# A change to a kernel

A Trainium2 kernel in raw Bass for eight cores. Each change is traced through the code before it is run; then its result is given, and at the end why.

## The inputs

From the reference program:

~~~python
kernel_name = 'mk_cond_seq_d1_seqx_r2_7b0f0c'
~~~

The reference program's inputs, by name, type and shape, before any split over the cores:

~~~text
x: float32 [2, 2048, 512]
cond_1024: float32 [2, 512]
L0_cond_ln1_w: float32 [512]
L0_cond_ln1_b: float32 [512]
L0_cond_ln2_w: float32 [512]
L0_cond_ln2_b: float32 [512]
L0_cond_ada_w: float32 [512, 3072]
L0_cond_ada_b: float32 [3072]
L0_cond_qkv_w: float32 [512, 1536]
L0_cond_qkv_b: float32 [1536]
L0_cond_proj_w: float32 [512, 512]
L0_cond_proj_b: float32 [512]
L0_cond_fc1_w: float32 [512, 2048]
L0_cond_fc1_b: float32 [2048]
L0_cond_fc2_w: float32 [2048, 512]
L0_cond_fc2_b: float32 [512]
~~~

## The kernel

This version passes the check below. Parts that the changes do not touch are left out, as marked.

~~~python
from contextlib import ExitStack
import numpy as np
import concourse.bass as bass
from concourse import mybir
F32 = mybir.dt.float32
F32R = mybir.dt.float32r
ALU = mybir.AluOpType
ACT = mybir.ActivationFunctionType
AX_X = mybir.AxisListType.X
NCORES = 8
P = 128
B, L, D = 2, 2048, 512
H, HD = 16, 32
FF = 4 * D
LN_EPS = 1e-5
KT = D // P
FT = FF // P
PER_ROW = NCORES // B
CH = L // PER_ROW
NCH = L // CH
TT = CH // P
HG = P // HD
NG = H // HG
NKT = L // P
SCALE = 1.0 / float(np.sqrt(np.float32(HD)))
NADA = 6
STACK = 3 * HD
PIECES = 3 * HG
C_COND, C_LN1W, C_LN1B, C_LN2W, C_LN2B = 0, 4, 8, 12, 16
C_ADAB = 20
C_QKVB = C_ADAB + NADA * KT
C_FC1B = C_QKVB + 3 * KT
N_COLS = C_FC1B + FT
OUT = []
# ... lines 35 to 43 left out
OUT.remove(("k", NCH - 1, 0))
OUT.insert(OUT.index(("v", NCH - 2, TT - 1)), ("k", NCH - 1, 0))
U = {item: u for u, item in enumerate(OUT)}
FIRST = [U[("k", c, 0)] for c in range(NCH)] + [len(OUT)]
KQ = [item for item in OUT if item[0] in "kq"]
NBANK = 3
NST = 4
FOUR_BANKS = 8
def slot(u):
    return u % (NBANK + 1) if u < FOUR_BANKS else u % NBANK
def turns_before(u):
    return [w for w in range(u) if slot(w) == slot(u)]
MXQ = HG * TT
MX = MXQ * NCH
AHEAD = 8
TURN_AT = NKT - 2
MX_COUNTS = (HG,) * TURN_AT + (2, AHEAD - 2)
RING = 4
LAG = 2
PAIRS, QUADS = NKT // 2, NKT // 4
LAST = NG - 1
EARLY = 4
def split_terms(a_hi, a_lo, b_hi, b_lo):
    return ((a_hi, b_hi), (a_hi, b_lo), (a_lo, b_hi))
def max_use(s, k):
    return (MX + 1) * s + k
def turn_use(s):
    return (MX + 1) * s + MX
MX_INSIDE = ((0,) * 11 + (2,), (2,) * 6 + (1, 1, 2, 1, 1, 2), (2,) * 13, (0, 0, 4, 4, 4, 4, 8))
def maxima_in_phase1(u):
    counts = [n for chunk in MX_INSIDE for n in chunk]
    at = sum(counts[:u])
    return [(m // MX, m % MX) for m in range(at, at + counts[u])]
HEADS = range(HG)
LAST_PAIRS = (0, 2, 4, 5)
LAST_PAIR_AT = {0: 4, 2: 8, 4: 12, 5: 16}
FIRST_DIRECT = 2
def paired(s, p):
    return s < LAST or p in LAST_PAIRS
def maxima_in_step(s, kt):
    if kt < TURN_AT:
        return [(s + 1, k) for k in range(AHEAD + sum(MX_COUNTS[:kt]), AHEAD + sum(MX_COUNTS[:kt + 1]))] if s + 1 < NG else []
    return [(s + 2, k) for k in range(sum(MX_COUNTS[TURN_AT:kt]), sum(MX_COUNTS[TURN_AT:kt + 1]))] if s + 2 < NG else []
def tile_at(c, pos):
    return pos - 2 if c == 0 else pos
def sum_units(s):
    return [(p, p % 2 == 1) for p in range(PAIRS)]
SUMS_AT = {p: 2 * p + 4 for p in range(PAIRS)}
DEN_AT, RECIP_AT, NORM_AT = 3, 6, 10
def pair_slot(s, p):
    return p % 4 if s < LAST else LAST_PAIRS.index(p)
def all_summed(s):
    return QUADS * (s + 1) if s < LAST else QUADS * LAST + 1
def overlay(nc, ctx, name, *layouts):
    made, size = {}, 0
    for layout in layouts:
        with ExitStack() as trial:
            for n, shape, dt in layout:
                made[n] = trial.enter_context(nc.sbuf_tensor(n, shape, dt))
        size = max(size, sum(int(np.prod(shape[1:])) for _, shape, _ in layout))
    ctx.enter_context(nc.sbuf_tensor(f"{name}_space", [P, size], F32))
    return made
def build(nc, ins, out):
    with ExitStack() as ctx:
        def sb(name, shape, dt=F32):
            return ctx.enter_context(nc.sbuf_tensor(name, shape, dt))
        def sem(name):
            return ctx.enter_context(nc.semaphore(name))
        k_dram = nc.dram_tensor("k_dram", [NG, NCH, P, 2, CH], F32)
        q_dram = nc.dram_tensor("q_dram", [NG, P, 2, CH], F32)
        rec_dram = nc.dram_tensor("rec_dram", [HG, CH], F32)
# ... lines 115 to 132 left out
        W = [P, KT, D]
# ... lines 134 to 139 left out
        r |= overlay(nc, ctx, "stack_b", [("ks1", full, F32R)],
                     [("wk_lo", W, F32R), ("wk_hi", W, F32R), ("wq_lo", W, F32R), ("wq_hi", W, F32R)],
                     [("wk_sp", [P, 2, KT, D], F32), ("ada2", W, F32), ("ada3", W, F32)],
                     [(f"w2_raw{n}", W, F32) for n in range(4)], [(f"w2_lo{n}", W, F32R) for n in range(4)])
        r |= overlay(nc, ctx, "values", [("vs", [P, NKT, D], F32)], [(f"w2_hi{n}", W, F32R) for n in range(4)])
        r |= overlay(nc, ctx, "query_stacks", [(f"qs{n}", [STACK + 1, HG, CH], F32R) for n in range(3)],
                     [("xm0", [P, D], F32), ("xm1", [P, D], F32), ("h32m0", W[:2] + [P], F32), ("h32m1", W[:2] + [P], F32),
# ... lines 147 to 167 left out
        st, part = [r[f"st{n}"] for n in range(NST)], r["part"]
        prob, pair = [r[f"prob{n}"] for n in range(RING)], [r[f"pair{n}"] for n in range(4)]
        aT, a_hi, a_lo, rec = r["aT"], r["a_hi"], r["a_lo"], r["rec"]
        wp_raw, wp_hi, wp_lo, xres, bp_bc, b2_bc = r["wp_raw"], r["wp_hi"], r["wp_lo"], r["xres"], r["bp_bc"], rec
# ... lines 172 to 176 left out
        bank = [ctx.enter_context(nc.psum_tensor(f"bank{n}", [P, CH], F32)) for n in range(8)]
# ... lines 178 to 197 left out
        w1_loaded = [sem(f"w1_loaded{n}") for n in range(4)]
        w2_loaded = [sem(f"w2_loaded{n}") for n in range(4)]
        out_stored = sem("out_stored")
        zeroed, pick_zeroed, consts_set, ident_done, ones_set = sem("zeroed"), sem("pick_zeroed"), sem("consts_set"), sem("ident_done"), sem("ones_set")
        expc_done, den_done, rden_done, silu_done, rep_done, pick_done = (sem(f"{n}_done") for n in ("expc", "den", "rden", "silu", "rep", "pick"))
        part_full, part_done, col_full, col_done = sem("part_full"), sem("part_done"), sem("col_full"), sem("col_done")
        mod_tmp, mod_done = sem("mod_tmp"), sem("mod_done")
        wk_hi_done, wk_lo_done, w_hi_done, w_lo_done = (sem(n) for n in ("wk_hi_done", "wk_lo_done", "w_hi_done", "w_lo_done"))
        b_rep_done, qkv_b_done = sem("b_rep_done"), sem("qkv_b_done")
        stats_done, mv_done, eps_done, rstd_done = sem("stats_done"), sem("mv_done"), sem("eps_done"), sem("rstd_done")
        xn_done, turned, hT_hi_done, hT_done = sem("xn_done"), sem("turned"), sem("hT_hi_done"), sem("hT_done")
        out_full, hi_done = sem("out_full"), sem("hi_done")
        out_free = [sem(f"out_free{n}") for n in range(NBANK + 1)]
        mx_full, mx_free, m16_done = sem("mx_full"), sem("mx_free"), sem("m16_done")
        s_full, exp_done, values_done, sums_done = sem("s_full"), sem("exp_done"), sem("values_done"), sem("sums_done")
        pool_pairs = sem("pool_pairs")
        o_copied, den_copied, rec_done, norm_done = sem("o_copied"), sem("den_copied"), sem("rec_done"), sem("norm_done")
        den_spread, rec_stored, rec_loaded, den_turned, rec_spread, rec_turned = sem("den_spread"), sem("rec_stored"), sem("rec_loaded"), sem("den_turned"), sem("rec_spread"), sem("rec_turned")
        wp_gated, wp_hi_done, wp_lo_done, res_biased = sem("wp_gated"), sem("wp_hi_done"), sem("wp_lo_done"), sem("res_biased")
        w1_hi_done, w1_lo_done = sem("w1_hi_done"), sem("w1_lo_done")
        w2_gated, w2_hi_done, w2_lo_done = sem("w2_gated"), sem("w2_hi_done"), sem("w2_lo_done")
        a_hi_done, a_hi_tiles, a_lo_done = sem("a_hi_done"), sem("a_hi_tiles"), sem("a_lo_done")
        proj_full, x1_done, xm_done, xm_turned, h32m_done = sem("proj_full"), sem("x1_done"), sem("xm_done"), sem("xm_turned"), sem("h32m_done")
        h2_hi_done, h2_done, f_full, g32_done, g_hi_done, g_done = (sem(n) for n in ("h2_hi_done", "h2_done", "f_full", "g32_done", "g_hi_done", "g_done"))
        fc2_done, acc_full, b2_gated, x1_biased, out_done = (sem(n) for n in ("fc2_done", "acc_full", "b2_gated", "x1_biased", "out_done"))
        def freed(u):
            return out_free[slot(u)], len(turns_before(u)) + 1
        def stored(n):
            kind, c, g = KQ[n]
            if (kind, c, g) == ("k", NCH - 1, 0):
                return k_loaded[0][c], 16 * PIECES
            return (k_stored[g], 16 * (c + 1)) if kind == "k" else (q_stored[g], 16)
        def score_bank(n):
            m = n - HG * NKT * LAST
            return ring_ps[n % NBANK] if m < 0 else (ring_ps + mx_ps)[m % (2 * NBANK)]
        def f_bank(f):
            return bank[f - 2] if 2 <= f < EARLY else f_ps[f % 2]
        def last_in_bank(f):
            return f - EARLY if f < EARLY + 2 else f - 2
        def turn_bank(n):
            return tr_first[n] if n < TT else tr_ps[n % 2]
        def pair_added(s, p, j):
            before = sum(paired(a, b) for a in range(NG) for b in range(PAIRS) if (a, b) < (s, p))
            return pool_pairs, HG * before + j + 1
        def add_pair(engine, s, p, j):
            n = PAIRS * s + pair_slot(s, p) if s == LAST else PAIRS * s + p
            if j == 0 and n >= 4:
                engine.wait_ge(sums_done, (n - 4) // 2 + 1)
            engine.wait_ge(exp_done, HG * (NKT * s + 2 * p + 1) + j + 1)
            engine.tensor_tensor(pair[pair_slot(s, p)][:, j, :], prob[2 * p % RING][:, j, :], prob[(2 * p + 1) % RING][:, j, :],
                                 ALU.add).then_inc(pool_pairs, 1)
        x_v = ins["x"].rearrange("(t p) d -> p t d", p=P)
        out_v = out.rearrange("(t p) d -> p t d", p=P)
        block = ctx.enter_context(nc.Block())
        @block.sync
        def _(sp):
            def load_x(h):
                if h >= 2:
                    sp.wait_ge(xn_done, 2 * h - 2)
                sp.dma_start(x_in[h % 2][:, :, :], x_v[:, 2 * h:2 * h + 2, :]).then_inc(x_loaded[h % 2], 16)
            def load_ada(n):
                sp.dma_start(ada[n][:, :, :], ins["ada_w"][n].rearrange("(k p) n -> p k n", p=P)).then_inc(ada_loaded[n], 16)
            def load_wk(n):
                half = slice(2 * n, 2 * n + 2)
                sp.dma_start(w_raw[0][:, half, :], ins["qkv_w"].rearrange("(k p) n -> p k n", p=P)[:, half, D:2 * D]).then_inc(wk_loaded[n], 16)
            def stage_out(n, u):
                kind, c, g = KQ[n]
                sp.wait_ge(*freed(u))
                dst = k_dram[g, c, :, :, :] if kind == "k" else q_dram[g, :, :, :]
                sp.dma_start(dst, st[n % NST][:, :, :].bitcast(F32)).then_inc(stored(n)[0], 16)
            def stack_k(n, u):
                _, c, g = KQ[n]
                sp.wait_ge(hi_done, n + 1)
                for at, half in enumerate((0, 0, 1)):
                    if half:
                        sp.wait_ge(*freed(u))
                    for j in range(HG):
                        sp.dma_start(ks[g][at * HD:(at + 1) * HD, j, c * CH:(c + 1) * CH].bitcast(F32),
                                     st[n % NST][j * HD:(j + 1) * HD, half, :].bitcast(F32)).then_inc(k_loaded[g][c], 16)
            def load_k(g, c):
                sp.wait_ge(k_stored[g], 16 * (c + 1))
                for at, half in enumerate((0, 0, 1)):
                    sp.dma_start(ks[g % 2][at * HD:(at + 1) * HD, :, c * CH:(c + 1) * CH].bitcast(F32),
                                 k_dram[g, c, :, half, :].rearrange("(j p) t -> p j t", p=HD)).then_inc(k_loaded[g][c], 16)
            def load_q(g):
                sp.wait_ge(q_stored[g], 16)
                for at, half in enumerate((0, 1, 0)):
                    sp.dma_start(qs[g % 3][at * HD:(at + 1) * HD, :, :].bitcast(F32),
                                 q_dram[g, :, half, :].rearrange("(j p) t -> p j t", p=HD)).then_inc(q_loaded[g], 16)
            def store_max(s):
                sp.wait_ge(mx_free, turn_use(s) + 1)
                sp.dma_start(qs[s % 3][STACK:STACK + 1, :, :].bitcast(F32).rearrange("o j (q p) -> o (j q) p", p=P),
                             mrow[:, :].bitcast(F32)).then_inc(m_loaded[s], 16)
            def invert(s):
                sp.wait_ge(den_copied, s + 1)
                sp.dma_start(den_flat[:, :], rec[0:P:HD, :].rearrange("j (r q) -> j r q", r=HD)).then_inc(den_spread, 16)
                sp.wait_ge(rec_done, s + 1)
                sp.dma_start(rec_dram[:, :].rearrange("j (r q) -> (j r) q", r=HD), rec_flat[:, :]).then_inc(rec_stored, 16)
                sp.wait_ge(rec_stored, 16 * (s + 1))
                sp.dma_start(rec[:, :], rec_dram[:, None, :].to_broadcast([HG, HD, CH])).then_inc(rec_loaded, 16)
# ... lines 298 to 363 left out
            def load_w1(n):
                sp.dma_start(w1_raw[n][:, :, :], ins["fc1_w"].rearrange("(k p) n -> p k n", p=P)[:, :, n * D:(n + 1) * D]).then_inc(w1_loaded[n], 16)
            def load_w2(n):
                sp.dma_start(w2_raw[n][:, :, :], ins["fc2_w"].rearrange("(f p) n -> p f n", p=P)[:, 4 * n:4 * n + 4, :]).then_inc(w2_loaded[n], 16)
# ... lines 368 to 371 left out
            sp.wait_ge(values_done, NKT * NG)
            sp.wait_ge(*pair_added(LAST, LAST_PAIRS[-1], HG - 1))
            for n in range(1, 4):
                load_w1(n)
# ... lines 376 to 382 left out
            sp.wait_ge(out_stored, 16 * TT)
        @block.gpsimd
        def _(pool):
            nc.gpsimd.memset(ident[:, :], 0.0).then_inc(zeroed, 1)
            nc.gpsimd.memset(minus_half[:, :], -0.5).then_inc(consts_set, 1)
            pool.wait_ge(zeroed, 1)
            nc.gpsimd.affine_select(out=ident[:, :], in_=ident[:, :], compare_op=ALU.not_equal, fill=1.0, base=0,
                                    pattern=[[-1, P]], channel_multiplier=1).then_inc(ident_done, 1)
            nc.gpsimd.memset(ones[:, :], 1.0).then_inc(consts_set, 1)
            def rstds(n, slot):
                pool.wait_ge(eps_done, n + 1)
                nc.gpsimd.tensor_tensor(rstd[:, slot:slot + 1], var_eps[:, slot:slot + 1], minus_half[:, :], ALU.pow).then_inc(rstd_done, 1)
            pool.wait_ge(consts_set, 1)
            for n in range(NKT):
                rstds(n, n % TT)
            for s in range(NG):
                for p in range(PAIRS):
                    if paired(s, p):
                        for j in range(HG):
                            add_pair(pool, s, p, j)
            for k in range(TT):
                rstds(NKT + k, k)
        @block.tensor
        def _(pe):
            def row_parts(dst, vec, mat, sem_):
                for k in range(KT):
                    last = nc.tensor.matmul(dst[k * HD:(k + 1) * HD, :], vec[:, k, :], mat[:, k, :], start=True, stop=True)
                last.then_inc(sem_, 1)
            def partials(dst, n, sem_):
                pe.wait_ge(ada_loaded[n], 16)
                row_parts(dst, silu_rep, ada[n], sem_)
            def columns(dst, n, sem_):
                for m in range(KT):
                    last = nc.tensor.matmul(dst[:, m:m + 1], part[:, n % 2, m * P:(m + 1) * P], pick4[:, 0:1], start=True, stop=True)
                last.then_inc(sem_, 1)
            def transposes(n):
                pe.wait_ge(xn_done, n + 1)
                if n >= TT:
                    pe.wait_ge(hT_done, n - 1)
                for j in range(KT):
                    last = nc.tensor.transpose(turn_bank(n)[:, j, :], xn[n % 2][:, j * P:(j + 1) * P], ident[:, :])
                last.then_inc(turned, 1)
            def maximum(s, k):
# ... lines 426 to 428 left out
                if j == 0 and q == 0:
                    pe.wait_ge(k_loaded[s][c], 16 * PIECES if (s, c) == (0, NCH - 1) else 48)
                n = max_use(s, k)
                if n >= NBANK:
                    pe.wait_ge(mx_free, n - NBANK + 1)
                elif n == 1:
                    pe.wait_ge(qkv_b_done, 3)
                elif n == 2:
                    pe.wait_ge(*freed(FOUR_BANKS - 1))
                nc.tensor.matmul(mx_ps[n % NBANK][:, :], qs[s % 3][0:STACK, j, q * P:(q + 1) * P],
                                 ks[s % 2][0:STACK, j, c * CH:(c + 1) * CH], start=True, stop=True).then_inc(mx_full, 1)
            def turn_max(s):
                n = turn_use(s)
                pe.wait_ge(m16_done, s + 1)
                pe.wait_ge(mx_free, n - NBANK + 1)
                nc.tensor.transpose(mx_ps[n % NBANK][0:MXQ, 0:P], m16[:, :], ident[:, :]).then_inc(mx_full, 1)
            def output(u, halfway=None):
# ... lines 446 to 449 left out
                if kind == "part":
                    if i > 2:
                        pe.wait_ge(out_full, u)
                    partials(dst, i, out_full)
                elif kind == "sum":
                    pe.wait_ge(*freed(U[("part", c, i)]))
                    if i in (2, 5):
# ... lines 457 to 459 left out
                else:
                    if u == FIRST[c]:
                        pe.wait_ge(hT_done, TT * (c + 1))
                    if c == 0 and (kind, i) in (("q", 0), ("v", 0)):
                        pe.wait_ge(w_lo_done, "kqv".index(kind))
                    w = "kqv".index(kind)
                    inner = maxima_in_phase1(u)
# ... lines 467 to 491 left out
            def early_ada(at, n):
                if at >= 1:
                    pe.wait_ge(part_done, at)
                partials(mx_ps[0], n, part_full)
            def early_bias(at, n):
                pe.wait_ge(part_done, at)
                pe.wait_ge(b_rep_done, 1)
                if n >= 1:
                    pe.wait_ge(w_loaded[n], 16)
                row_parts(mx_ps[0], mod_b_rep, w_raw[n], part_full)
            def early_columns(at):
                pe.wait_ge(part_done, at + 1)
                if at in (1, 2):
                    pe.wait_ge(col_done, at)
                elif at >= 3:
                    pe.wait_ge(qkv_b_done, at - 2)
                columns(mx_ps[1], at, col_full)
            def keep_busy(count):
                for _ in range(count):
                    nc.tensor.matmul(ring_ps[0][:, 0:P], ident[:, :], ident[:, :], start=True, stop=True)
# ... lines 512 to 525 left out
            def first_terms(u, k):
                f = slice(u * P, (u + 1) * P)
                for n, (lhs, rhs) in enumerate(split_terms(w_hi[0][:, k, f], w_lo[0][:, k, f], hT_hi[0][:, k, :], hT_lo[0][:, k, :])):
                    last = nc.tensor.matmul(ring_ps[u][:, :], lhs, rhs, start=(k == 0 and n == 0), stop=(k == KT - 1 and n == 2))
                if k == KT - 1:
                    last.then_inc(out_full, 1)
# ... lines 532 to 541 left out
            for u, (kind, c, i) in enumerate(OUT):
                if u >= 2:
                    output(u, halfway=(lambda u=u: early_columns(u)) if u <= 4 else None)
                if u in (2, 3):
                    early_bias(u + 1, u - 1)
# ... lines 547 to 550 left out
            def score(s, kt, j):
                n = HG * (NKT * s + kt) + j
                m = n - HG * NKT * LAST
                if m >= 2 * NBANK:
                    pe.wait_ge(exp_done, n - 2 * NBANK + 1)
                elif m >= NBANK:
                    pe.wait_ge(mx_free, turn_use(LAST) + 1)
                elif n < NBANK:
                    for u in range(len(OUT) - NBANK, len(OUT)):
                        if u % NBANK == n:
                            pe.wait_ge(*freed(u))
                else:
                    pe.wait_ge(exp_done, n - NBANK + 1)
                nc.tensor.matmul(score_bank(n)[:, :], ks[s % 2][:, j, kt * P:(kt + 1) * P], qs[s % 3][:, j, :],
                                 start=True, stop=True).then_inc(s_full, 1)
            def values(s, kt):
                if kt == 0 and s >= 1:
                    pe.wait_ge(o_copied, s)
                pe.wait_ge(exp_done, HG * (NKT * s + kt + 1))
                for j in range(HG):
                    f = slice(s * P + j * HD, s * P + (j + 1) * HD)
                    last = nc.tensor.matmul(o_ps[j * HD:(j + 1) * HD, :], vs[:, kt, f], prob[kt % RING][:, j, :],
                                            start=(kt == 0), stop=(kt == NKT - 1))
                last.then_inc(values_done, 1)
            def key_sums(s, p, ends):
                if p == 0 and s >= 1:
                    pe.wait_ge(den_copied, s)
                pe.wait_ge(*pair_added(s, p, HG - 1))
                for j in range(HG):
                    last = nc.tensor.matmul(den_ps[j * HD:(j + 1) * HD, :], ones[:, :], pair[pair_slot(s, p)][:, j, :],
                                            start=(s < LAST and p == 0), stop=(s < LAST and (p, ends) == sum_units(s)[-1]))
                if ends:
                    last.then_inc(sums_done, 1)
            def direct_sums(kt):
                if kt == FIRST_DIRECT:
                    pe.wait_ge(den_copied, LAST)
                for j in range(HG):
                    last = nc.tensor.matmul(den_ps[j * HD:(j + 1) * HD, :], ones[:, :], prob[kt % RING][:, j, :],
                                            start=(kt == FIRST_DIRECT), stop=(kt == NKT - 1))
                if kt == NKT - 1:
                    last.then_inc(sums_done, 1)
            def values_last(kt):
                pe.wait_ge(exp_done, HG * (NKT * LAST + kt + 1))
                if not paired(LAST, kt // 2):
                    direct_sums(kt)
                values(LAST, kt)
            def narrow(s, kt):
                if kt < LAG and s >= 1:
                    values(s - 1, NKT - 2)
                    values(s - 1, NKT - 1)
                for n in (kt - 2, kt - 1):
                    if n >= 0 and s == LAST:
                        values_last(n)
                    elif n >= 0:
                        values(s, n)
                for p in range(PAIRS):
                    if s < LAST and SUMS_AT[p] == kt:
                        key_sums(s, p, p % 2 == 1)
                    if s >= 1 and SUMS_AT[p] == NKT + kt:
                        key_sums(s - 1, p, p % 2 == 1)
                    if s == LAST and p in LAST_PAIRS and LAST_PAIR_AT[p] == kt:
                        key_sums(s, p, False)
            def proj(k, g):
                tok = slice(k * P, (k + 1) * P)
                for n, (lhs, rhs) in enumerate(split_terms(a_hi[:, g, tok], a_lo[:, g, tok], wp_hi[:, g, :], wp_lo[:, g, :])):
                    last = nc.tensor.matmul(proj_ps[k][:, :], lhs, rhs, start=(g == 0 and n == 0), stop=(g == LAST and n == 2))
                return last
            for s in range(NG):
                pe.wait_ge(m_loaded[s], 16)
                if s == 1:
                    pe.wait_ge(ones_copied, 16)
                if s == 0:
                    pe.wait_ge(ones_set, 32)
                    pe.wait_ge(consts_set, 2)
                for kt in range(NKT):
                    todo = maxima_in_step(s, kt)
                    turning = s + 1 < NG and kt == TURN_AT
                    for j in range(HG):
                        part_j = todo[len(todo) * j // HG:len(todo) * (j + 1) // HG] if not turning else todo if j == HG - 1 else []
                        behind = turning or kt % 2 == 0 and j in (1, 2)
                        if not behind:
# ... lines 632 to 643 left out
            def turn_den():
                pe.wait_ge(den_copied, NG)
                for q in range(TT):
                    last = nc.tensor.transpose(den_turn[:, q, :], rec[:, q * P:(q + 1) * P], ident[:, :])
                last.then_inc(den_turned, 1)
            def turn_rec():
                pe.wait_ge(rec_spread, 1)
                for q in range(TT):
                    last = nc.tensor.transpose(rec_ps[:, q * P:(q + 1) * P], rec[:, q * P:(q + 1) * P], ident[:, :])
                last.then_inc(rec_turned, 1)
            def proj_last(k):
                pe.wait_ge(a_lo_done, LAST + k + 1)
                proj(k, LAST).then_inc(proj_full, 1)
            def turn_m(k):
                pe.wait_ge(xm_done, k + 1)
                if k == 0:
                    pe.wait_ge(o_copied, NG)
                if k >= 2:
                    pe.wait_ge(h32m_done, k - 1)
                for j in range(KT):
                    last = nc.tensor.transpose(tr_ps[k % 2][:, j, :], xm[k % 2][:, j * P:(j + 1) * P], ident[:, :])
                last.then_inc(xm_turned, 1)
            values_last(NKT - 2)
            key_sums(LAST, LAST_PAIRS[-1], False)
            values_last(NKT - 1)
            def fc1(f, half=None):
                if half is None:
                    if f % 4 == 0:
                        pe.wait_ge(w1_lo_done, f // 4 + 1)
                    pe.wait_ge(g32_done, last_in_bank(f) + 1)
                    tok = slice(0, CH)
                else:
                    tok = slice(half * CH // 2, (half + 1) * CH // 2)
                n, at = f // 4, slice(f % 4 * P, (f % 4 + 1) * P)
                for k in range(KT):
                    for m, (lhs, rhs) in enumerate(split_terms(w1_hi[n][:, k, at], w1_lo[n][:, k, at], h2_hi[:, k, tok], h2_lo[:, k, tok])):
                        last = nc.tensor.matmul(f_bank(f)[:, tok], lhs, rhs, start=(k == 0 and m == 0), stop=(k == KT - 1 and m == 2))
                if half != 0:
                    last.then_inc(f_full, 1)
# ... lines 683 to 697 left out
            def early_fc1(f):
                if f == 0:
                    pe.wait_ge(w1_lo_done, 1)
                    pe.wait_ge(norm_done, LAST + TT)
                    pe.wait_ge(h2_done, 2)
                if f >= 2:
                    pe.wait_ge(x1_done, f - 1)
                fc1(f, 0)
# ... lines 706 to 740 left out
        def _(act):
            def upper_h(n):
                c, tok = n // TT, slice(n % TT * P, (n % TT + 1) * P)
                act.wait_ge(turned, n + 1)
                if n % TT == 0 and c >= 1:
                    act.wait_ge(out_full, max(FIRST[c - 1], 1))
                nc.scalar.activation(hT_hi[c % 2][:, :, tok], turn_bank(n)[:, :, :], ACT.Copy).then_inc(hT_hi_done, 1)
            def copy_part(at):
                act.wait_ge(part_full, at + 1)
                if at >= 2:
                    act.wait_ge(col_full, at - 1)
                nc.scalar.activation(part[:, at % 2, :], mx_ps[0][:, :], ACT.Copy).then_inc(part_done, 1)
            act.wait_ge(cols_loaded, 16)
            nc.scalar.activation(expc[:, :], cols[:, C_COND:C_COND + KT], ACT.Exp, scale=-1.0).then_inc(expc_done, 1)
            def upper(n):
                act.wait_ge(w_loaded[n], 16)
                act.wait_ge(mod_done, 1)
                for k in range(KT):
                    nc.scalar.activation(w_hi[n][:, k, :], w_raw[n][:, k, :], ACT.Identity, scale=mod_w[:, 0, k:k + 1]).then_inc(w_hi_done, 1)
            def upper_k():
                act.wait_ge(mod_done, 1)
                for k in range(KT):
                    act.wait_ge(wk_loaded[k // 2], 16)
                    nc.scalar.activation(w_hi[0][:, k, :], w_raw[0][:, k, :], ACT.Identity, scale=mod_w[:, 0, k:k + 1]).then_inc(wk_hi_done, 1)
# ... lines 765 to 773 left out
            for u, (kind, c, i) in enumerate(OUT):
                src = out_ps[slot(u)]
                if kind in "kq":
                    n = KQ.index((kind, c, i))
                    act.wait_ge(out_full, u + 1)
                    if n >= NST:
                        act.wait_ge(*stored(n - NST))
                    act.wait_ge(qkv_b_done, 1 if kind == "k" else 2)
                    at = (KT if kind == "k" else 0) + i
                    nc.scalar.activation(st[n % NST][:, 0, :], src[:, :], ACT.Identity, bias=qkv_b[:, at:at + 1]).then_inc(hi_done, 1)
# ... lines 784 to 798 left out
            def exponential(s, kt, j):
                n = NKT * s + kt
                act.wait_ge(s_full, HG * n + j + 1)
                if n >= RING:
                    act.wait_ge(values_done, n - RING + 1)
                    if paired((n - RING) // NKT, (n - RING) % NKT // 2):
                        act.wait_ge(*pair_added((n - RING) // NKT, (n - RING) % NKT // 2, j))
                nc.scalar.activation(prob[kt % RING][:, j, :], score_bank(HG * n + j)[:, :], ACT.Exp, scale=SCALE).then_inc(exp_done, 1)
            def copy_outputs(s):
                act.wait_ge(values_done, NKT * (s + 1))
                nc.scalar.activation(aT[:, s, :], o_ps[:, :], ACT.Copy).then_inc(o_copied, 1)
            def upper1(n):
                act.wait_ge(w1_loaded[n], 16)
                if n == 1:
                    act.wait_ge(sums_done, all_summed(LAST))
                nc.scalar.activation(w1_hi[n][:, :, :], w1_raw[n][:, :, :], ACT.Copy).then_inc(w1_hi_done, 1)
            def copy_denominators(s):
                act.wait_ge(sums_done, all_summed(s))
                if s >= 1:
                    act.wait_ge(norm_done, s)
                nc.scalar.activation(rec[:, :], den_ps[:, :], ACT.Copy).then_inc(den_copied, 1)
# ... lines 820 to 829 left out
            def upper_a(k):
                act.wait_ge(norm_done, LAST + k + 1)
                act.wait_ge(qkv_b_done, 3)
                tok, at = slice(k * P, (k + 1) * P), 2 * KT + LAST
                nc.scalar.activation(a_hi[:, LAST, tok], aT[:, LAST, tok], ACT.Identity, bias=qkv_b[:, at:at + 1]).then_inc(a_hi_tiles, 1)
            def upper2(n):
                act.wait_ge(w2_gated, n + 1)
                if n == 0:
                    act.wait_ge(values_done, NKT * NG)
                nc.scalar.activation(w2_hi[n][:, :, :], w2_raw[n][:, :, :], ACT.Copy).then_inc(w2_hi_done, 1)
            def upper_m(k):
                act.wait_ge(xm_turned, k + 1)
                if k >= 2:
                    act.wait_ge(h2_done, k - 1)
                for j in range(KT):
                    last = nc.scalar.activation(h32m[k % 2][:, j, :], tr_ps[k % 2][:, j, :], ACT.Identity,
                                                bias=mod_b[:, 1, j:j + 1], scale=mod_w[:, 1, j:j + 1])
                last.then_inc(h32m_done, 1)
                act.wait_ge(h32m_done, k + 1)
                nc.scalar.activation(h2_hi[:, :, k * P:(k + 1) * P], h32m[k % 2][:, :, :], ACT.Copy).then_inc(h2_hi_done, 1)
# ... lines 850 to 868 left out
        def _(dve):
            def tile_stats(n, x, slot):
                nc.vector.bn_stats(stats[:, slot, :], x).then_inc(stats_done, 1)
                dve.wait_ge(stats_done, n + 1)
                nc.vector.tensor_copy(scrap[:, 0:2], cols[:, 0:2])
                nc.vector.bn_aggr(mv[:, slot, :], stats[:, slot, :]).then_inc(mv_done, 1)
                dve.wait_ge(mv_done, n + 1)
                nc.vector.tensor_scalar(var_eps[:, slot:slot + 1], mv[:, slot, 1:2], LN_EPS, None, ALU.add).then_inc(eps_done, 1)
            def x_stats(n):
                dve.wait_ge(x_loaded[n // 2 % 2], 16 * (n // 4 + 1))
                tile_stats(n, x_in[n // 2 % 2][:, n % 2, :], n % TT)
            def normalise(n):
                dve.wait_ge(rstd_done, n + 1)
                if n >= 2:
                    dve.wait_ge(turned, n - 1)
                slot = n % TT
                nc.vector.tensor_scalar(xn[n % 2][:, :], x_in[n // 2 % 2][:, n % 2, :], mv[:, slot, 0:1], rstd[:, slot:slot + 1],
                                        ALU.subtract, ALU.mult).then_inc(xn_done, 1)
            def lower_h(n):
                c, tok = n // TT, slice(n % TT * P, (n % TT + 1) * P)
                dve.wait_ge(hT_hi_done, n + 1)
                nc.vector.tensor_tensor(hT_lo[c % 2][:, :, tok], turn_bank(n)[:, :, :], hT_hi[c % 2][:, :, tok].bitcast(F32),
                                        ALU.subtract).then_inc(hT_done, 1)
            def lower(n):
                if n == 2:
                    dve.wait_ge(part_full, 5)
                for k in range(KT):
                    dve.wait_ge(w_hi_done, KT * (n - 1) + k + 1)
                    last = nc.vector.scalar_tensor_tensor(w_lo[n][:, k, :], w_raw[n][:, k, :], mod_w[:, 0, k:k + 1], w_hi[n][:, k, :].bitcast(F32),
                                                          ALU.mult, ALU.subtract)
                last.then_inc(w_lo_done, 1)
            def lower_k(k):
                dve.wait_ge(wk_hi_done, k + 1)
                nc.vector.scalar_tensor_tensor(w_lo[0][:, k, :], w_raw[0][:, k, :], mod_w[:, 0, k:k + 1], w_hi[0][:, k, :].bitcast(F32),
                                               ALU.mult, ALU.subtract).then_inc(wk_lo_done, 1)
            def modulation_scale(n):
                lw = (C_LN1W, C_LN2W)[n]
                nc.vector.scalar_tensor_tensor(mod_w[:, n, :], mod[:, 2 * n + 1, :], 1.0, cols[:, lw:lw + KT], ALU.add, ALU.mult).then_inc(mod_done, 1)
            def modulation_shift(n):
                lb = (C_LN1B, C_LN2B)[n]
                nc.vector.scalar_tensor_tensor(mod_t[:, n, :], mod[:, 2 * n + 1, :], 1.0, cols[:, lb:lb + KT], ALU.add, ALU.mult).then_inc(mod_tmp, 1)
                dve.wait_ge(mod_tmp, n + 1)
                nc.vector.tensor_tensor(mod_b[:, n, :], mod_t[:, n, :], mod[:, 2 * n, :], ALU.add).then_inc(mod_done, 1)
            def maximum(s, k):
                n = max_use(s, k)
                c, jq = k // MXQ, k % MXQ
                dve.wait_ge(mx_full, n + 1)
                nc.vector.tensor_reduce(mpart[:, jq, c:c + 1], mx_ps[n % NBANK][:, :], AX_X, ALU.max).then_inc(mx_free, 1)
            def combine(s):
                dve.wait_ge(mx_free, max_use(s, MX - 1) + 1)
                nc.vector.tensor_reduce(m16[:, :], mpart[:, :, :], AX_X, ALU.max).then_inc(m16_done, 1)
            def negate(s):
                n = turn_use(s)
                dve.wait_ge(mx_full, n + 1)
                if s >= 1:
                    dve.wait_ge(m_loaded[s - 1], 16)
                nc.vector.tensor_scalar(mrow[:, :], mx_ps[n % NBANK][0:MXQ, 0:P], -1.0, None, ALU.mult).then_inc(mx_free, 1)
# ... lines 926 to 930 left out
            dve.wait_ge(expc_done, 1)
            nc.vector.tensor_scalar(den[:, :], expc[:, :], 1.0, None, ALU.add).then_inc(den_done, 1)
            dve.wait_ge(den_done, 1)
            nc.vector.reciprocal(rden[:, :], den[:, :]).then_inc(rden_done, 1)
# ... lines 935 to 939 left out
            def modulation_column(at, n):
                dve.wait_ge(col_full, at + 1)
                nc.vector.tensor_tensor(mod[:, n, :], mx_ps[1][:, 0:KT], cols[:, C_ADAB + n * KT:C_ADAB + (n + 1) * KT], ALU.add).then_inc(col_done, 1)
                dve.wait_ge(col_done, at + 1)
            def bias_column(at, n):
                dve.wait_ge(col_full, at + 1)
                nc.vector.tensor_tensor(qkv_b[:, n * KT:(n + 1) * KT], mx_ps[1][:, 0:KT], cols[:, C_QKVB + n * KT:C_QKVB + (n + 1) * KT], ALU.add).then_inc(qkv_b_done, 1)
            x_stats(0)
            x_stats(1)
# ... lines 949 to 969 left out
            for u, (kind, c, i) in enumerate(OUT):
# ... lines 971 to 982 left out
                if kind in "kq":
# ... lines 984 to 986 left out
                    nc.vector.scalar_tensor_tensor(st[n % NST][:, 1, :], src[:, :], qkv_b[:, col:col + 1], st[n % NST][:, 0, :].bitcast(F32),
                                                   ALU.add, ALU.subtract).then_inc(out_free[b], 1)
                elif kind == "sum":
                    dve.wait_ge(out_full, u + 1)
                    if i in (2, 5):
                        dve.wait_ge(bc_loaded, 32)
                        nc.vector.tensor_tensor(gates[:, i // 3, :], src[:, :], gates[:, i // 3, :], ALU.add).then_inc(out_free[b], 1)
                    else:
                        nc.vector.tensor_tensor(mod[:, i - 1, :], src[:, 0:KT], cols[:, C_ADAB + i * KT:C_ADAB + (i + 1) * KT], ALU.add).then_inc(out_free[b], 1)
                    if i == 4:
                        dve.wait_ge(*freed(u))
# ... lines 998 to 1007 left out
            def reciprocals(s):
                dve.wait_ge(den_spread, 16 * (s + 1))
                nc.vector.reciprocal(rec_flat[:, :], den_flat[:, :]).then_inc(rec_done, 1)
            def late_work():
                def gate_wp():
                    dve.wait_ge(wp_loaded, 16)
                    nc.vector.tensor_tensor(wp_raw[:, :, :], wp_raw[:, :, :], gates[:, 0:1, :].to_broadcast([P, KT, D]), ALU.mult).then_inc(wp_gated, 1)
                def gate_bias():
                    dve.wait_ge(tail_loaded, 32)
                    nc.vector.tensor_tensor(bp_bc[:, :], bp_bc[:, :], gates[:, 0, :], ALU.mult).then_inc(res_biased, 1)
                def add_bias():
                    dve.wait_ge(res_biased, 1)
                    nc.vector.tensor_tensor(xres[:, :, :], xres[:, :, :], bp_bc[:, :].rearrange("p (o d) -> p o d", o=1).to_broadcast([P, TT, D]), ALU.add).then_inc(res_biased, 1)
                def wp_upper():
                    dve.wait_ge(wp_gated, 1)
                    nc.vector.tensor_copy(wp_hi[:, :, :], wp_raw[:, :, :]).then_inc(wp_hi_done, 1)
                def wp_lower():
                    dve.wait_ge(wp_hi_done, 1)
                    nc.vector.tensor_tensor(wp_lo[:, :, :], wp_raw[:, :, :], wp_hi[:, :, :].bitcast(F32), ALU.subtract).then_inc(wp_lo_done, 1)
                def w1_upper():
                    dve.wait_ge(w1_loaded[0], 16)
                    nc.vector.tensor_copy(w1_hi[0][:, :, :], w1_raw[0][:, :, :]).then_inc(w1_hi_done, 1)
                def w1_lower():
                    dve.wait_ge(w1_hi_done, 1)
                    nc.vector.tensor_tensor(w1_lo[0][:, :, :], w1_raw[0][:, :, :], w1_hi[0][:, :, :].bitcast(F32), ALU.subtract).then_inc(w1_lo_done, 1)
                def split_a(g):
                    at = 2 * KT + g
                    dve.wait_ge(norm_done, g + 1)
                    dve.wait_ge(res_biased, 2)
                    dve.wait_ge(qkv_b_done, 3)
                    nc.vector.tensor_scalar(a_hi[:, g, :], aT[:, g, :], qkv_b[:, at:at + 1], None, ALU.add).then_inc(a_hi_done, 1)
                    dve.wait_ge(a_hi_done, g + 1)
                    nc.vector.scalar_tensor_tensor(a_lo[:, g, :], aT[:, g, :], qkv_b[:, at:at + 1], a_hi[:, g, :].bitcast(F32),
                                                   ALU.add, ALU.subtract).then_inc(a_lo_done, 1)
                return {4: [gate_wp, wp_upper, wp_lower], 5: [gate_bias, add_bias], 6: [w1_upper], 9: [w1_lower, lambda: split_a(0)],
                        14: [lambda: split_a(1)], 15: [lambda: split_a(2)]}
# ... lines 1044 to 1061 left out
            def normalise_a(k):
                tok = slice(k * P, (k + 1) * P)
                nc.vector.tensor_tensor(aT[:, LAST, tok], aT[:, LAST, tok], rec_ps[:, tok], ALU.mult).then_inc(norm_done, 1)
            def lower_a(k):
                tok, at = slice(k * P, (k + 1) * P), 2 * KT + LAST
                dve.wait_ge(a_hi_tiles, k + 1)
                nc.vector.scalar_tensor_tensor(a_lo[:, LAST, tok], aT[:, LAST, tok], qkv_b[:, at:at + 1], a_hi[:, LAST, tok].bitcast(F32),
                                               ALU.add, ALU.subtract).then_inc(a_lo_done, 1)
            def residual(k):
                dve.wait_ge(proj_full, k + 1)
                dve.wait_ge(res_biased, 2)
                nc.vector.tensor_tensor(xres[:, k, :], proj_ps[k][:, :], xres[:, k, :], ALU.add).then_inc(x1_done, 1)
                dve.wait_ge(x1_done, k + 1)
                tile_stats(NKT + k, xres[:, k, :], k)
            def normalise_m(k):
                dve.wait_ge(rstd_done, NKT + k + 1)
                if k >= 2:
                    dve.wait_ge(xm_turned, k - 1)
                nc.vector.tensor_scalar(xm[k % 2][:, :], xres[:, k, :], mv[:, k, 0:1], rstd[:, k:k + 1], ALU.subtract, ALU.mult).then_inc(xm_done, 1)
            def split_m(k):
                tok = slice(k * P, (k + 1) * P)
                dve.wait_ge(h2_hi_done, k + 1)
                nc.vector.tensor_tensor(h2_lo[:, :, tok], h32m[k % 2][:, :, :], h2_hi[:, :, tok].bitcast(F32), ALU.subtract).then_inc(h2_done, 1)
# ... lines 1085 to 1092 left out
            def lower2(n):
                dve.wait_ge(w2_hi_done, n + 1)
                nc.vector.tensor_tensor(w2_lo[n][:, :, :], w2_raw[n][:, :, :], w2_hi[n][:, :, :].bitcast(F32), ALU.subtract).then_inc(w2_lo_done, 1)
            def lower1(n):
                dve.wait_ge(w1_hi_done, n + 1)
                nc.vector.tensor_tensor(w1_lo[n][:, :, :], w1_raw[n][:, :, :], w1_hi[n][:, :, :].bitcast(F32), ALU.subtract).then_inc(w1_lo_done, 1)
            def quarter1(k):
                dve.wait_ge(w1_hi_done, 2)
                done = nc.vector.tensor_tensor(w1_lo[1][:, k, :], w1_raw[1][:, k, :], w1_hi[1][:, k, :].bitcast(F32), ALU.subtract)
                if k == KT - 1:
                    done.then_inc(w1_lo_done, 1)
            def gate_w2(n):
                dve.wait_ge(w2_loaded[n], 16)
                nc.vector.tensor_tensor(w2_raw[n][:, :, :], w2_raw[n][:, :, :], gates[:, 1:2, :].to_broadcast([P, 4, D]), ALU.mult).then_inc(w2_gated, 1)
            def gate_b2():
                dve.wait_ge(b2_loaded, 16)
                nc.vector.tensor_tensor(b2_bc[:, :], b2_bc[:, :], gates[:, 1, :], ALU.mult).then_inc(b2_gated, 1)
            def add_b2(k):
                dve.wait_ge(b2_gated, 1)
                dve.wait_ge(xm_done, k + 1)
                nc.vector.tensor_tensor(xres[:, k, :], xres[:, k, :], b2_bc[:, :], ALU.add).then_inc(x1_biased, 1)
            for k in range(TT):
                normalise_a(k)
# ... lines 1116 to 1150 left out
            for k in range(TT):
                dve.wait_ge(acc_full, k + 1)
                dve.wait_ge(x1_biased, k + 1)
                nc.vector.tensor_tensor(xres[:, k, :], acc_ps[k][:, :], xres[:, k, :], ALU.add).then_inc(out_done, 1)
_COLUMNS = ("ln1_w", "ln1_b", "ln2_w", "ln2_b", "ada_b", "qkv_b", "fc1_b")
_WHOLE = ("qkv_w", "ada_b", "proj_w", "proj_b", "fc1_w", "fc2_w", "fc2_b")
def build_program(nc, shapes):
    ins = {name: nc.dram_tensor(f"in_{name}", shape, F32, kind="ExternalInput").ap() for name, shape in shapes.items()}
    out = nc.dram_tensor("out_0", (CH, D), F32, kind="ExternalOutput").ap()
    build(nc, ins, out)
# ... lines 1161 to 1182 left out
~~~

## The check

Each version is built for the chip and then run in the instruction-level simulator with its race detector on. The run must end, and the outputs must be finite and agree with the reference within bounds. A version can fail by a data race, a semaphore race, a deadlock, NaN or inf, wrong values, a read of memory that it has not written, or a refusal by the build. The simulator fills memory that was never written with NaN and refuses most reads of bytes that still belong to an earlier tile.

## Change 1, to the kernel above

~~~diff
--- before.py
+++ after.py
@@ -76,7 +76,7 @@
     return [(m // MX, m % MX) for m in range(at, at + counts[u])]
 HEADS = range(HG)
 LAST_PAIRS = (0, 2, 4, 5)
-LAST_PAIR_AT = {0: 4, 2: 8, 4: 12, 5: 16}
+LAST_PAIR_AT = {2: 10, 4: 12, 5: 16}
 FIRST_DIRECT = 2
 def paired(s, p):
     return s < LAST or p in LAST_PAIRS
@@ -86,14 +86,15 @@
     return [(s + 2, k) for k in range(sum(MX_COUNTS[TURN_AT:kt]), sum(MX_COUNTS[TURN_AT:kt + 1]))] if s + 2 < NG else []
 def tile_at(c, pos):
     return pos - 2 if c == 0 else pos
-def sum_units(s):
-    return [(p, p % 2 == 1) for p in range(PAIRS)]
-SUMS_AT = {p: 2 * p + 4 for p in range(PAIRS)}
+ADDED_TO = {0: 1, 2: 3, 4: 5}
+LAST_ADDED_TO = {0: 2}
+SUMS_AT = {1: 10, 3: 14, 6: 16, 5: 18, 7: 18}
+SUMMED = list(SUMS_AT)
 DEN_AT, RECIP_AT, NORM_AT = 3, 6, 10
 def pair_slot(s, p):
     return p % 4 if s < LAST else LAST_PAIRS.index(p)
 def all_summed(s):
-    return QUADS * (s + 1) if s < LAST else QUADS * LAST + 1
+    return len(SUMMED) * (s + 1) if s < LAST else len(SUMMED) * LAST + 1
 def overlay(nc, ctx, name, *layouts):
     made, size = {}, 0
     for layout in layouts:
@@ -210,7 +211,7 @@
         out_free = [sem(f"out_free{n}") for n in range(NBANK + 1)]
         mx_full, mx_free, m16_done = sem("mx_full"), sem("mx_free"), sem("m16_done")
         s_full, exp_done, values_done, sums_done = sem("s_full"), sem("exp_done"), sem("values_done"), sem("sums_done")
-        pool_pairs = sem("pool_pairs")
+        pool_pairs, pairs_joined = sem("pool_pairs"), sem("pairs_joined")
         o_copied, den_copied, rec_done, norm_done = sem("o_copied"), sem("den_copied"), sem("rec_done"), sem("norm_done")
         den_spread, rec_stored, rec_loaded, den_turned, rec_spread, rec_turned = sem("den_spread"), sem("rec_stored"), sem("rec_loaded"), sem("den_turned"), sem("rec_spread"), sem("rec_turned")
         wp_gated, wp_hi_done, wp_lo_done, res_biased = sem("wp_gated"), sem("wp_hi_done"), sem("wp_lo_done"), sem("res_biased")
@@ -239,10 +240,17 @@
         def pair_added(s, p, j):
             before = sum(paired(a, b) for a in range(NG) for b in range(PAIRS) if (a, b) < (s, p))
             return pool_pairs, HG * before + j + 1
+        def joined(s, p):
+            into = list(ADDED_TO.values()) if s < LAST else list(LAST_ADDED_TO.values())
+            return pairs_joined, 16 * (len(ADDED_TO) * s + into.index(p) + 1)
         def add_pair(engine, s, p, j):
-            n = PAIRS * s + pair_slot(s, p) if s == LAST else PAIRS * s + p
-            if j == 0 and n >= 4:
-                engine.wait_ge(sums_done, (n - 4) // 2 + 1)
+            if j == 0:
+                n = pair_slot(s, p) if s == LAST else p
+                before = (s, n - 4) if n >= 4 else (s - 1, n + 4)
+                if before[0] >= 0 and before[1] in ADDED_TO:
+                    engine.wait_ge(*joined(before[0], ADDED_TO[before[1]]))
+                elif before[0] >= 0:
+                    engine.wait_ge(sums_done, len(SUMMED) * before[0] + SUMMED.index(before[1]) + 1)
             engine.wait_ge(exp_done, HG * (NKT * s + 2 * p + 1) + j + 1)
             engine.tensor_tensor(pair[pair_slot(s, p)][:, j, :], prob[2 * p % RING][:, j, :], prob[(2 * p + 1) % RING][:, j, :],
                                  ALU.add).then_inc(pool_pairs, 1)
@@ -400,6 +408,10 @@
                     if paired(s, p):
                         for j in range(HG):
                             add_pair(pool, s, p, j)
+                        for a, b in (ADDED_TO if s < LAST else LAST_ADDED_TO).items():
+                            if b == p:
+                                pool.wait_ge(*pair_added(s, p, HG - 1))
+                                nc.gpsimd.dma_start(pair[pair_slot(s, b)][:, :, :], pair[pair_slot(s, a)][:, :, :], accum_op=ALU.add).then_inc(pairs_joined, 16)
             for k in range(TT):
                 rstds(NKT + k, k)
         @block.tensor
@@ -572,14 +584,17 @@
                     last = nc.tensor.matmul(o_ps[j * HD:(j + 1) * HD, :], vs[:, kt, f], prob[kt % RING][:, j, :],
                                             start=(kt == 0), stop=(kt == NKT - 1))
                 last.then_inc(values_done, 1)
-            def key_sums(s, p, ends):
-                if p == 0 and s >= 1:
+            def key_sums(s, p):
+                if s < LAST and p == SUMMED[0] and s >= 1:
                     pe.wait_ge(den_copied, s)
-                pe.wait_ge(*pair_added(s, p, HG - 1))
+                if p in (ADDED_TO if s < LAST else LAST_ADDED_TO).values():
+                    pe.wait_ge(*joined(s, p))
+                else:
+                    pe.wait_ge(*pair_added(s, p, HG - 1))
                 for j in range(HG):
                     last = nc.tensor.matmul(den_ps[j * HD:(j + 1) * HD, :], ones[:, :], pair[pair_slot(s, p)][:, j, :],
-                                            start=(s < LAST and p == 0), stop=(s < LAST and (p, ends) == sum_units(s)[-1]))
-                if ends:
+                                            start=(s < LAST and p == SUMMED[0]), stop=(s < LAST and p == SUMMED[-1]))
+                if s < LAST:
                     last.then_inc(sums_done, 1)
             def direct_sums(kt):
                 if kt == FIRST_DIRECT:
@@ -603,13 +618,14 @@
                         values_last(n)
                     elif n >= 0:
                         values(s, n)
-                for p in range(PAIRS):
+                for p in SUMMED:
                     if s < LAST and SUMS_AT[p] == kt:
-                        key_sums(s, p, p % 2 == 1)
+                        key_sums(s, p)
                     if s >= 1 and SUMS_AT[p] == NKT + kt:
-                        key_sums(s - 1, p, p % 2 == 1)
-                    if s == LAST and p in LAST_PAIRS and LAST_PAIR_AT[p] == kt:
-                        key_sums(s, p, False)
+                        key_sums(s - 1, p)
+                for p in LAST_PAIR_AT:
+                    if s == LAST and LAST_PAIR_AT[p] == kt:
+                        key_sums(s, p)
             def proj(k, g):
                 tok = slice(k * P, (k + 1) * P)
                 for n, (lhs, rhs) in enumerate(split_terms(a_hi[:, g, tok], a_lo[:, g, tok], wp_hi[:, g, :], wp_lo[:, g, :])):
@@ -664,7 +680,7 @@
                     last = nc.tensor.transpose(tr_ps[k % 2][:, j, :], xm[k % 2][:, j * P:(j + 1) * P], ident[:, :])
                 last.then_inc(xm_turned, 1)
             values_last(NKT - 2)
-            key_sums(LAST, LAST_PAIRS[-1], False)
+            key_sums(LAST, LAST_PAIRS[-1])
             values_last(NKT - 1)
             def fc1(f, half=None):
                 if half is None:
~~~

### Trace

1. The diff, hunk by hunk.
   - `LAST_PAIR_AT` loses key 0 and moves pair 2 to kt 10.
   - `sum_units` goes. `ADDED_TO`, `LAST_ADDED_TO`, a sparse `SUMS_AT` and `SUMMED` arrive, and `all_summed` changes. These concern semaphore `sums_done`.
   - A new semaphore `pairs_joined` is added.
   - `joined(s, p)` is new, and the slot-reuse waits in `add_pair` are rewritten (buffers `pair[0..3]`).
   - The Pool queue gains an accumulating DMA, `pair[a]` into `pair[b]`, with +16 on `pairs_joined`.
   - `key_sums` drops `ends`, waits on `joined` for joined pairs, and changes its start and stop flags (`den_ps`).
   - `narrow` loops over `SUMMED` and `LAST_PAIR_AT`.
   - The tail call of `key_sums` loses an argument.

2. Constants: NG=4, NKT=16, HG=4, PAIRS=8, LAST=3. `SUMMED` is [1, 3, 6, 5, 7], with indices 0 to 4. For s<3 the pairs 0, 2 and 4 are folded into 1, 3 and 5, while 6 and 7 stand alone, so all eight are counted once. For s=3 pair 0 is folded into 2, pairs 4 and 5 stand alone, and pairs 1, 3, 6 and 7 come through `direct_sums`. Nothing is lost or doubled.

3. Does `sums_done` still reach its targets? Each group s<3 gives 5, so `all_summed` is 5, 10, 15. In the last group `if s < LAST` suppresses the increments, and `direct_sums(15)` adds one: 16 = 5*3+1. This matches. The order on PE is pair 1 at kt 10, 3 at kt 14, 6 at the next kt 0, then 5 and 7 at the next kt 2, the same as the indices.

4. Is the `den_ps` group well formed? Pair 1 starts with start=True after `pe.wait_ge(den_copied, s)`, and pair 7 stops. In the last group kt 2 starts, behind `den_copied` 3. That copy needs `sums_done` 15, issued in narrow(3,2), while `values_last(2)` comes at kt 3 or later. Pair 2 at kt 10 and pair 4 at kt 12 add to it, pair 5 comes after `values_last(14)`, and kt 15 closes. The flags hold.

5. Can a pair slot be overwritten early? For group s, pair 4 (slot 0) waits `joined(s,1)`. Pair 5 (slot 1) waits `sums_done` 5s+1, pair 6 waits `joined(s,3)`, and pair 7 waits 5s+2. In the next group pair 0 waits `joined(s,5)`, pair 1 waits 5s+4, pair 2 waits 5s+3, and pair 3 waits 5s+5. In the last group the slots 0 to 3 have predecessors (2,4), (2,5), (2,6) and (2,7): `joined(2,5)`=144, then 14, 13 and 15. Each names the right last reader, provided that the `joined` count is trustworthy.

6. Does a cycle arise? Pool's pair 5 needs PE at kt 10. PE at kt 10 needs join 1, issued after pair 1, and scores that depend on exponentials up to about kt 9, which need the adds of pairs 1 and 2. Those need only the previous group's sums, issued by kt 2. Exponential 6 needs the add of pair 1, which needs the sum of pair 5 at kt 2, earlier than kt 6. Pair 7 needs the sum at kt 14 and is first required by exponential 2 of the next group. The sum of pair 7 at kt 2 needs only that add. No cycle shows; exact score placement is partly left out.

7. Are the DMA's operands ready and legal? `pool.wait_ge(*pair_added(s, p, HG - 1))` precedes it, and the count is cumulative over both pairs, so source and destination writes are complete. Slots: (0→1), (2→3), (0→1), and 0→1 in the last group. Accumulate and a float32r destination are both allowed from GpSimd by the Trainium skill's DMA page. The declared dtype of `pair` is left out. The page also warns about an accumulate beside another access of the same bytes; the destination has no other writer until the sum is done. No refusal is established.

8. Is `pairs_joined` a sound count? The waits are for intermediate values: `joined(0,1)`=16, `joined(0,3)`=32, `joined(0,5)`=48. Pool in group 0 runs: adds of pair 0, adds of pair 1, DMA J1, adds of pair 2, adds of pair 3, DMA J3, then pair 4 with its wait for 16. Does anything between J1 and J3 wait for J1? Pair 2 and pair 3 in group 0 have no predecessor (s-1<0), so only `exp_done` and `pool_pairs` are waited on. In group 1 they wait for `sums_done` 3 and 5, both about group 0. PE reaches its own wait for J1 only at kt 10, while J3 needs only exponentials through kt 7. Thus J3 can be issued with J1 still in flight.

9. Does the shared queue order the two? The Trainium skill's page on DMA says that two DMAs through one engine are not ordered in their writes, and that a semaphore rises by one per SDMA engine. It states that with two DMAs in flight on one semaphore, the wait for the earlier one's total can be filled by the later one's early completions, and asks for one semaphore per in-flight slot. Here the wait for 16 on PE (`key_sums(0,1)`) and on Pool (before pair 4 overwrites slot 0) can be met by a mix of J1 and J3 increments. J1 may still be reading `pair[0]` or writing `pair[1]`.

10. Is that repeated elsewhere? J5 is issued after pair 5. Before it, Pool waits for `joined(s,1)` and `sums_done` 5s+1, neither of which covers J3; the wait for `joined(s,3)` stands before pair 6, after J5. PE's sum of pair 3 is at kt 14, with J5 issuable once exponential 11 is done. So 16*(3s+2) is ambiguous as well. J5 against the next group's J1 is ordered, since pair 0 waits for the full count.

11. Does the surrounding code tolerate such sharing? `wk_loaded[n]`, `m_loaded[s]`, `w1_loaded[n]` and `k_loaded[g][c]` are split per transfer or waited at totals. `k_stored[g]` is shared over c, but the ring wait `act.wait_ge(*stored(n - NST))` finishes a store before its staging buffer is reused, which spaces successive chunks. No shown use has an intermediate wait over two open DMAs like this one.

12. Weighing: counts, slots, flags and progress all close. The one fault is structural and present in every group before the last: two DMAs open on `pairs_joined` with waits at partial totals. The first place is group 0, J1 and J3 against the wait for 16. The memory race on `pair[0]` and `pair[1]` follows from the same ambiguity, so the semaphore finding ranks first. The remaining doubt is whether the detector treats two DMAs from one Pool queue as ordered. The forecast is a semaphore race.

Verdict before the run: it fails with a semaphore race (chance of passing: 22 in 100).

### Result

The version failed with a semaphore race.

~~~text
SemaphoreRace: Pool (I-355) waits for semaphore $204 pairs_joined >= 16, which can be met by Pool (I-335) (incremented it to 16) and also by Pool (I-353) (incremented it to 32): on hardware the wait may pass after either.
~~~

## Trying a fix

Steps 8 to 10 found it: on `pairs_joined` ($204), I-355's wait for 16 stands before pair 4, I-335 is the join into pair 1, I-353 the join into pair 3.

~~~diff
--- before.py
+++ after.py
@@ -212,5 +212,5 @@
         mx_full, mx_free, m16_done = sem("mx_full"), sem("mx_free"), sem("m16_done")
         s_full, exp_done, values_done, sums_done = sem("s_full"), sem("exp_done"), sem("values_done"), sem("sums_done")
-        pool_pairs, pairs_joined = sem("pool_pairs"), sem("pairs_joined")
+        pool_pairs, pairs_joined = sem("pool_pairs"), [sem(f"pairs_joined{n}") for n in range(2)]
         o_copied, den_copied, rec_done, norm_done = sem("o_copied"), sem("den_copied"), sem("rec_done"), sem("norm_done")
         den_spread, rec_stored, rec_loaded, den_turned, rec_spread, rec_turned = sem("den_spread"), sem("rec_stored"), sem("rec_loaded"), sem("den_turned"), sem("rec_spread"), sem("rec_turned")
@@ -243,5 +243,6 @@
         def joined(s, p):
             into = list(ADDED_TO.values()) if s < LAST else list(LAST_ADDED_TO.values())
-            return pairs_joined, 16 * (len(ADDED_TO) * s + into.index(p) + 1)
+            i = into.index(p)
+            return pairs_joined[i % 2], 16 * ((2 - i % 2) * s + i // 2 + 1)
         def add_pair(engine, s, p, j):
             if j == 0:
@@ -412,5 +413,5 @@
                             if b == p:
                                 pool.wait_ge(*pair_added(s, p, HG - 1))
-                                nc.gpsimd.dma_start(pair[pair_slot(s, b)][:, :, :], pair[pair_slot(s, a)][:, :, :], accum_op=ALU.add).then_inc(pairs_joined, 16)
+                                nc.gpsimd.dma_start(pair[pair_slot(s, b)][:, :, :], pair[pair_slot(s, a)][:, :, :], accum_op=ALU.add).then_inc(joined(s, b)[0], 16)
             for k in range(TT):
                 rstds(NKT + k, k)
~~~

Joins into pairs 1 and 5 share semaphore 0 at 16*(2s+1) and 16*(2s+2); the join into pair 3 has semaphore 1 at 16*(s+1). Pool waits for each total before issuing the next join on that semaphore: before pair 4, before the next group's pair 0, and before pair 6. The last join reaches 112. One more semaphore is needed, and a hidden memory race or an accumulation fault remains possible, but the printed slot waits close, so passing is likely. Chance of passing: 84 in 100.

The patched version passed the check.

The pass confirms in build and simulator, not on a chip, that alternating two semaphores cures the fault. The change keeps its joins, its sparse sums and the overlap of the joins into pairs 1 and 3, at the price of one more semaphore. No wait is added. The printed code shows no other place to mend. The three hunks depend on one another and were tested together.

## Why change 1 failed

The rule comes from the message and from the Trainium skill's DMA page: each DMA raises its semaphore through up to sixteen engines that finish independently, so a partial total is sound only if no later DMA on that semaphore can be open beside the one waited for. Before the change there was no join: PE read each pair behind `pool_pairs`, which Pool's adds raise by one each.

A chip could be harmed too: pair 4's add could overwrite `pair[0]` while the join still reads it, or `key_sums` could read an unfinished `pair[1]`.

The trace in hindsight. Step 8 decided it: it shows that J3 can be issued while J1 is open. Step 9 supplies the rule. Recounted, 144, then 14, 13 and 15 hold in step 5, as do 5, 10, 15 and 16 in step 3.

Step 10's second ambiguity, at 16*(3s+2), is real by the code. The patched version removes it by keeping J3 on a semaphore apart from J1 and J5. Those two may share one because pair 4 waits for J1 before J5 is issued, and, as step 10 ends, pair 0 waits for J5 before the next group's J1.

Step 11's remark on `k_stored[g]` rests on the partly left-out order of `OUT`, and step 6 on left-out score placement. The first result settles the detector doubt in step 12: one Pool queue does not order the two. The patched version's pass settles, for build and simulator, step 7's doubt about the accumulating DMA and step 6's about progress.

To carry over. When a change adds several DMAs that increment one semaphore and waits at partial totals, check for each wait whether a later DMA can be issued before the earlier one has been waited for; issue from one Pool queue does not order their completions.
